# Rescheduling the batch pipeline: the last diagonal block and its degrees move into the next pass, with a shared turn plan and a half-by-half output drain

A Trainium2 kernel in raw Bass, reviewed for correctness before it was run.

## The reference

~~~python
import numpy as np
import jax
import jax.numpy as jnp
def _softmax(x, axis=-1):
    return jax.nn.softmax(x, axis=axis)
def _gelu(x):
    return jax.nn.gelu(x, approximate=True)
def _silu(x):
    return jax.nn.silu(x)
def _sigmoid(x):
    return jax.nn.sigmoid(x)
def _layernorm(x, axis=-1, eps=1e-05):
    m = jnp.mean(x, axis=axis, keepdims=True)
    v = jnp.var(x, axis=axis, keepdims=True)
    return (x - m) / jnp.sqrt(v + eps)
def _scatter_add(tgt, idx, src, axis=0):
    return tgt.at[idx].add(src)
def _segment_sum(src, seg, n):
    return jax.ops.segment_sum(src, seg, n)
kernel_name = 'mk_adj_resnorm_d1_adj_r2_c9d2d6'
def setup_inputs(seed: int=0):
    np.random.seed(seed)
    _w = jnp.asarray
    def _rec_inputs():
        import jax
        import jax.numpy as jnp
        _gk = jax.random.key(seed)
        x = -0.000929 + 1 * jax.random.normal(jax.random.fold_in(_gk, 1), (8, 2048, 64), jnp.float32)
        _a = jax.random.bernoulli(jax.random.fold_in(_gk, 2), 0.00390625, (8, 2048, 2048))
        _a = jnp.logical_or(_a, jnp.swapaxes(_a, -1, -2))
        _a = jnp.logical_or(_a, jnp.eye(2048, dtype=bool))
        _af = _a.astype(jnp.float32)
        _af = _af * jax.random.uniform(jax.random.fold_in(_gk, 3), (8, 2048, 2048), jnp.float32, 0.05, 1)
        adj = _af
        return (x, adj)
    x, adj = _rec_inputs()
    def _L0_gnn_setup():
        import jax, jax.numpy as jnp
        import numpy as np
        B, N, C, R = (4, 2048, 64, 16)
        EPS = 1e-12
        key = jax.random.key(seed)
        k_x, k_w, k_u = jax.random.split(key, 3)
        x = jax.random.normal(k_x, (B, N, C), dtype=jnp.float32)
        W = jax.random.uniform(k_w, (B, N, N), dtype=jnp.float32)
        U = 0.01 * jax.random.normal(k_u, (N, R), dtype=jnp.float32)
        w_scale = jnp.asarray(1.0, dtype=jnp.float32)
        return {'x': x, 'W': W, 'U': U, 'w_scale': w_scale}
    _L0_gnn_all = _L0_gnn_setup()
    _L0_gnn_in = {k: v for k, v in _L0_gnn_all.items() if k in ('U', 'w_scale')}
    del _L0_gnn_all
    return {'x': x, 'adj': adj, 'L0_gnn_U': _L0_gnn_in['U'], 'L0_gnn_w_scale': _L0_gnn_in['w_scale']}
def reference(x, adj, L0_gnn_U, L0_gnn_w_scale):
    import jax
    import jax.numpy as jnp
    def _L0_gnn_ref(x, W, U, w_scale):
        import jax, jax.numpy as jnp
        import numpy as np
        B, N, C, R = (4, 2048, 64, 16)
        EPS = 1e-12
        Ws = 0.5 * (W + jnp.swapaxes(W, -1, -2))
        A = jax.nn.sigmoid(U @ U.T)
        K = Ws * A[None, :, :]
        deg = jnp.maximum(K.sum(axis=-1), EPS)
        d = jax.lax.rsqrt(deg)
        K = K * d[:, :, None] * d[:, None, :]
        return w_scale * jnp.einsum('bnm,bmc->bnc', K, x)
    x = _layernorm(x + _L0_gnn_ref(x, adj, L0_gnn_U, L0_gnn_w_scale), axis=-1)
    return x
_drawn_inputs = setup_inputs
def setup_inputs(seed=0):
    import zlib
    import numpy as np
    out = dict(_drawn_inputs(seed))
    spreads = {}
    factors = {'L0_gnn_U': 64.0}
    for name, (base, spread) in spreads.items():
        noise = np.random.default_rng([zlib.crc32(name.encode()), seed]).standard_normal(out[name].shape)
        drawn = base * np.exp(spread * noise) if base else spread * noise
        out[name] = jnp.asarray(drawn.astype(out[name].dtype))
    for name, factor in factors.items():
        out[name] = (out[name] * factor).astype(out[name].dtype)
    return out
~~~

## The kernel before

This version passed the check below.

~~~python
import concourse.bass as bass
from concourse import mybir
from contextlib import ExitStack
def graph_conv_norm(nc: bass.Bass, x: bass.AP, adj: bass.AP, U: bass.AP, w_scale: bass.AP, out: bass.AP):
    fp32 = mybir.dt.float32
    ALU = mybir.AluOpType
    ACT = mybir.ActivationFunctionType
    AX = mybir.AxisListType
    B, N, C = x.shape
    R = U.shape[1]
    P = 128
    NT = N // P
    S = 4
    SQ = S * P
    HALF = SQ // 2
    EPS_DEG = 1e-12
    EPS_LN = 1e-5
    STEPS = [(I, J) for I in range(S) for J in range(I, S)]
    NS = len(STEPS)
    ROWS = [(s, r) for s in range(NS) for r in range(S)]
    SUMS = len(ROWS)
    MIRROR_AT = {}
    for s, r in ROWS:
        if r or STEPS[s][0] != STEPS[s][1]:
            MIRROR_AT[s, r] = len(MIRROR_AT)
    MIRRORS = len(MIRROR_AT)
    LAG = 10
    LAG_K = 6
    BEATS = SUMS + LAG + LAG_K
    def at_beat(t, lag):
        return ROWS[t - lag] if 0 <= t - lag < SUMS else None
    A_AT, a_cols = {}, 0
    for s, (I, J) in enumerate(STEPS):
        for r in range(S):
            A_AT[s, r] = a_cols
            a_cols += SQ - r * P if I == J else SQ
    adj_v = adj.rearrange("b (i r p) m -> b i p r m", r=S, p=P)
    x_v = x.rearrange("b (t p) c -> b p t c", p=P)
    out_v = out.rearrange("b (t p) c -> b p t c", p=P)
    U_v = U.rearrange("(t p) r -> p t r", p=P)
    ctx = ExitStack()
    with ctx:
        def sb(name, shape):
            return ctx.enter_context(nc.sbuf_tensor(name, shape, fp32))
        def sem(name):
            return ctx.enter_context(nc.semaphore(name))
        K = sb("K", [P, S, S, S, SQ])
        A = sb("A", [P, a_cols])
        work = sb("work", [P, 2 * NT * C])
        xs = work[:, 0:NT * C].rearrange("p (t c) -> p t c", c=C)
        yT = work[:, 0:NT * C]
        z = work[:, NT * C:2 * NT * C].rearrange("p (t c) -> p t c", c=C)
        UT = work[:, 0:N]
        Un = A[:, a_cols - NT * R:a_cols].rearrange("p (t r) -> p t r", r=R)
        Us = K[:, S - 1, S - 1, :, :].rearrange("p a (b q) -> p (a b) q", q=P)
        ident = sb("ident", [P, P])
        part = sb("part", [P, NT, S + 1])
        deg2 = sb("deg2", [P, NT])
        deg = sb("deg", [P, NT])
        root = sb("root", [P, NT])
        inv = sb("inv", [P, NT])
        nwt = sb("nwt", [P, NT])
        d = sb("d", [P, NT])
        dw = sb("dw", [P, NT])
        wsc = sb("wsc", [P, 1])
        wsh = sb("wsh", [P, 1])
        zsum = sb("zsum", [P, NT])
        nmean = sb("nmean", [P, NT])
        zsq = sb("zsq", [P, NT])
        var = sb("var", [P, NT])
        rstd = sb("rstd", [P, NT])
        acc = ctx.enter_context(nc.psum_tensor("acc", [P, S * HALF], fp32))
        psT = ctx.enter_context(nc.psum_tensor("psT", [P, 2, SQ], fp32))
        psM = ctx.enter_context(nc.psum_tensor("psM", [P, 2, SQ], fp32))
        psY = ctx.enter_context(nc.psum_tensor("psY", [P, NT * C], fp32))
        outer_bank = [psY[:, 0:SQ], psY[:, SQ:2 * SQ], acc[:, 0:SQ], acc[:, SQ:2 * SQ]]
        w_in = [[[sem(f"w_in_{I}{J}{r}") for r in range(S)] for J in range(S)] for I in range(S)]
        u_in = sem("u_in")
        s_in = sem("s_in")
        x_in = sem("x_in")
        r_in = sem("r_in")
        out_done = sem("out_done")
        zeros = sem("zeros")
        ident_ready = sem("ident_ready")
        part_zero = sem("part_zero")
        u_spread = sem("u_spread")
        ut_ready = sem("ut_ready")
        ut_copied = sem("ut_copied")
        uu_ready = sem("uu_ready")
        a_ready = sem("a_ready")
        wt_ready = sem("wt_ready")
        sum_done = sem("sum_done")
        k_up = sem("k_up")
        kt_ready = sem("kt_ready")
        k_low = sem("k_low")
        deg_step = sem("deg_step")
        deg_ready = sem("deg_ready")
        root_ready = sem("root_ready")
        xs_ready = sem("xs_ready")
        dw_ready = sem("dw_ready")
        product_done = sem("product_done")
        yT_ready = sem("yT_ready")
        y_ready = sem("y_ready")
        z_ready = sem("z_ready")
        nmean_ready = sem("nmean_ready")
        centred = sem("centred")
        zsq_ready = sem("zsq_ready")
        var_ready = sem("var_ready")
        std_ready = sem("std_ready")
        ln_step = sem("ln_step")
        rstd_ready = sem("rstd_ready")
        norm_done = sem("norm_done")
        block = ctx.enter_context(nc.Block())
        @block.sync
        def _(sp):
            def load(b, I, J, r):
                sp.dma_start(K[:, I, J, r, :], adj_v[b, I, :, r, J * SQ:(J + 1) * SQ]).then_inc(w_in[I][J][r], 16)
            def load_step(b, s, first):
                I, J = STEPS[s]
                for r in range(S):
                    if not first:
                        sp.wait_ge(product_done, (b - 1) * SUMS + s * S + r + 1)
                    load(b, J, I, r)
                if I != J:
                    for r in range(S):
                        load(b, I, J, r)
            sp.dma_start(Un, U_v).then_inc(u_in, 16)
            sp.dma_start(wsc[:, :], w_scale.partition_broadcast(P)).then_inc(s_in, 16)
            for s in range(NS):
                if s == NS - 1:
                    sp.wait_ge(ut_ready, 1)
                load_step(0, s, True)
            sp.wait_ge(uu_ready, SUMS)
            sp.dma_start(xs, x_v[0]).then_inc(x_in, 16)
            with sp.Fori(1, B) as b:
                for s in range(NS):
                    load_step(b, s, False)
                sp.wait_ge(y_ready, b)
                sp.dma_start(xs, x_v[b]).then_inc(x_in, 16)
        @block.tensor
        def _(pe):
            def outer(s):
                I, J = STEPS[s]
                for r in range(S):
                    c0 = r * P if I == J else 0
                    if s:
                        pe.wait_ge(a_ready, (s - 1) * S + r + 1)
                    i = I * S + r
                    nc.tensor.matmul(outer_bank[r][:, 0:SQ - c0], UT[:, i * P:(i + 1) * P],
                                     UT[:, J * SQ + c0:(J + 1) * SQ], start=True, stop=True).then_inc(uu_ready, 1)
            def transpose_w(b, s, r, first):
                I, J = STEPS[s]
                g = s * S + r
                if r == 0:
                    for c in range(S):
                        pe.wait_ge(w_in[J][I][c], 16 * (b + 1))
                if not first or g >= 2:
                    pe.wait_ge(sum_done, b * SUMS + g - 1)
                for c in range(r if I == J else 0, S):
                    last = nc.tensor.transpose(psT[:, g % 2, c * P:(c + 1) * P],
                                               K[:, J, I, c, r * P:(r + 1) * P], ident[:, :])
                last.then_inc(wt_ready, 1)
            def transpose_k(b, s, c, first):
                I, J = STEPS[s]
                if (s, c) not in MIRROR_AT:
                    return
                g = MIRROR_AT[s, c]
                pe.wait_ge(k_up, b * SUMS + s * S + (c if I == J else S))
                if not first or g >= 2:
                    pe.wait_ge(k_low, b * MIRRORS + g - 1)
                for r in range(c if I == J else S):
                    last = nc.tensor.transpose(psM[:, g % 2, r * P:(r + 1) * P],
                                               K[:, I, J, r, c * P:(c + 1) * P], ident[:, :])
                last.then_inc(kt_ready, 1)
            def product(b, s, r):
                I, J = STEPS[s]
                if r == 0:
                    pe.wait_ge(xs_ready, b * S + J + 1)
                for rows, cols in ((I, J), (J, I))[:1 if I == J else 2]:
                    for h in range(2):
                        moving = K[:, rows, cols, r, :].rearrange("p (k h q) -> p k h q", h=2, q=P)[:, :, h, :]
                        into = acc[h * C:(h + 1) * C, cols * HALF:(cols + 1) * HALF]
                        last = nc.tensor.matmul(into.rearrange("p (k q) -> p k q", q=P), xs[:, rows * S + r, :],
                                                moving, start=(s in (0, 2) and rows == 0 and r == 0),
                                                stop=(s == NS - 1 and r == S - 1), skip_group_check=True)
                last.then_inc(product_done, 1)
            def transpose_y(b):
                pe.wait_ge(yT_ready, 2 * (b + 1))
                for q in range(NT // 2):
                    last = nc.tensor.transpose(psY[:, q * P:(q + 1) * P], yT[:, q * P:(q + 1) * P], ident[:, :])
                last.then_inc(y_ready, 1)
            pe.wait_ge(u_spread, 1)
            pe.wait_ge(ident_ready, 1)
            for t in range(NT):
                into = psY if t < NT // 2 else acc
                t0 = t % (NT // 2) * P
                last = nc.tensor.transpose(into[:, t0:t0 + P], Us[:, t, :], ident[:, :])
            last.then_inc(ut_ready, 1)
            pe.wait_ge(ut_copied, 2)
            outer(0)
            for t in range(SUMS + LAG_K):
                if row := at_beat(t, 0):
                    transpose_w(0, *row, True)
                if t % S == 1 and t // S + 1 < NS:
                    outer(t // S + 1)
                if row := at_beat(t, LAG_K):
                    transpose_k(0, *row, True)
            with pe.Fori(1, B) as b:
                for t in range(BEATS):
                    if row := at_beat(t, LAG):
                        transpose_w(b, *row, False)
                    if row := at_beat(t, 0):
                        product(b - 1, *row)
                    if row := at_beat(t, LAG + LAG_K):
                        transpose_k(b, *row, False)
                    if t == SUMS + 1:
                        transpose_y(b - 1)
            for row in ROWS:
                product(B - 1, *row)
            transpose_y(B - 1)
        @block.vector
        def _(dve):
            def sum_row(b, s, r):
                I, J = STEPS[s]
                g, c0 = s * S + r, r * P if I == J else 0
                dve.wait_ge(w_in[I][J][r], 16 * (b + 1))
                dve.wait_ge(wt_ready, b * SUMS + g + 1)
                row = K[:, I, J, r, c0:SQ]
                nc.vector.tensor_tensor(row, psT[:, g % 2, c0:SQ], row, ALU.add).then_inc(sum_done, 1)
            def times_a(b, s, r, first):
                I, J = STEPS[s]
                g, c0 = s * S + r, r * P if I == J else 0
                dve.wait_ge(sum_done, b * SUMS + g + 1)
                if first:
                    dve.wait_ge(a_ready, g + 1)
                row = K[:, I, J, r, c0:SQ]
                nc.vector.scalar_tensor_tensor(row, row, 1.0, A[:, A_AT[s, r]:A_AT[s, r] + SQ - c0], ALU.mult, ALU.mult,
                                               accum_out=part[:, I * S + r, J:J + 1]).then_inc(k_up, 1)
            def build(b, t, first):
                if row := at_beat(t, 0):
                    sum_row(b, *row)
                if row := at_beat(t, 1):
                    times_a(b, *row, first)
            def rsqrt(square, root_in, to, done, step, at):
                nc.vector.reciprocal(inv[:, :], root_in).then_inc(step, 1)
                dve.wait_ge(step, at + 1)
                nc.vector.tensor_tensor(nwt[:, :], inv[:, :], inv[:, :], ALU.mult).then_inc(step, 1)
                dve.wait_ge(step, at + 2)
                nc.vector.scalar_tensor_tensor(nwt[:, :], nwt[:, :], -0.5, square, ALU.mult, ALU.mult).then_inc(step, 1)
                dve.wait_ge(step, at + 3)
                nc.vector.scalar_tensor_tensor(to, nwt[:, :], 1.5, inv[:, :], ALU.add, ALU.mult).then_inc(done, 1)
            def scale_x(b):
                dve.wait_ge(k_up, (b + 1) * SUMS)
                dve.wait_ge(k_low, (b + 1) * MIRRORS)
                nc.vector.reduce_sum(deg2[:, :], part[:, :, :], AX.X).then_inc(deg_step, 1)
                dve.wait_ge(deg_step, 5 * b + 1)
                nc.vector.tensor_scalar(deg[:, :], deg2[:, :], 0.5, EPS_DEG, ALU.mult, ALU.max).then_inc(deg_ready, 1)
                dve.wait_ge(root_ready, b + 1)
                rsqrt(deg[:, :], root[:, :], d[:, :], deg_step, deg_step, 5 * b + 1)
                dve.wait_ge(deg_step, 5 * b + 5)
                dve.wait_ge(x_in, 16 * (b + 1))
                for I in range(S):
                    rows = xs[:, I * S:(I + 1) * S, :]
                    nc.vector.tensor_tensor(rows, rows, d[:, I * S:(I + 1) * S].unsqueeze(2).to_broadcast([P, S, C]),
                                            ALU.mult).then_inc(xs_ready, 1)
            def scale_y(b):
                nc.vector.tensor_scalar(dw[:, :], d[:, :], wsh[:, 0:1], None, ALU.mult).then_inc(dw_ready, 1)
            def residual(b):
                dve.wait_ge(y_ready, b + 1)
                dve.wait_ge(r_in, 16 * (b + 1))
                dve.wait_ge(dw_ready, b + 1)
                for t in range(NT):
                    last = nc.vector.scalar_tensor_tensor(z[:, t, :], psY[:, t * C:(t + 1) * C], dw[:, t:t + 1],
                                                          z[:, t, :], ALU.mult, ALU.add, accum_out=zsum[:, t:t + 1])
                last.then_inc(z_ready, 1)
                dve.wait_ge(z_ready, b + 1)
                nc.vector.tensor_scalar(nmean[:, :], zsum[:, :], -1.0 / C, None, ALU.mult).then_inc(nmean_ready, 1)
            def deviation(b):
                dve.wait_ge(zsq_ready, b + 1)
                nc.vector.tensor_scalar(var[:, :], zsq[:, :], 1.0 / C, EPS_LN, ALU.mult, ALU.add).then_inc(var_ready, 1)
                dve.wait_ge(std_ready, b + 1)
                rsqrt(var[:, :], zsum[:, :], rstd[:, :], rstd_ready, ln_step, 3 * b)
            nc.vector.memset(part[:, :, S:S + 1], 0.0).then_inc(part_zero, 1)
            nc.vector.memset(Us[:, :, R:P], 0.0)
            dve.wait_ge(u_in, 16)
            nc.vector.tensor_copy(Us[:, :, 0:R], Un).then_inc(u_spread, 1)
            dve.wait_ge(s_in, 16)
            nc.vector.tensor_scalar(wsh[:, :], wsc[:, :], 0.5, None, ALU.mult)
            dve.wait_ge(ut_ready, 1)
            for h, src in enumerate((psY, acc)):
                nc.vector.tensor_copy(UT[:, h * N // 2:(h + 1) * N // 2], src[:, :]).then_inc(ut_copied, 1)
            for t in range(SUMS + 1):
                build(0, t, True)
            scale_x(0)
            scale_y(0)
            with dve.Fori(1, B) as b:
                for t in range(SUMS + 1):
                    build(b, t, False)
                scale_x(b)
                residual(b - 1)
                scale_y(b)
                deviation(b - 1)
            residual(B - 1)
            deviation(B - 1)
        @block.scalar
        def _(act):
            def sigmoid(s, r):
                I, J = STEPS[s]
                g, n = s * S + r, SQ - r * P if I == J else SQ
                act.wait_ge(uu_ready, g + 1)
                nc.scalar.activation(A[:, A_AT[s, r]:A_AT[s, r] + n], outer_bank[r][:, 0:n],
                                     ACT.Sigmoid).then_inc(a_ready, 1)
            def mirror(b, s, c):
                I, J = STEPS[s]
                if (s, c) not in MIRROR_AT:
                    return
                g, n, at = MIRROR_AT[s, c], c * P if I == J else SQ, S if I == J else I
                act.wait_ge(kt_ready, b * MIRRORS + g + 1)
                nc.scalar.activation(K[:, J, I, c, 0:n], psM[:, g % 2, 0:n], ACT.Copy,
                                     accum_out=part[:, J * S + c, at:at + 1]).then_inc(k_low, 1)
            def drain_y(b):
                act.wait_ge(product_done, (b + 1) * SUMS)
                for h in range(2):
                    nc.scalar.copy(yT[:, h * SQ:(h + 1) * SQ], acc[:, h * SQ:(h + 1) * SQ]).then_inc(yT_ready, 1)
            def squares(b):
                act.wait_ge(centred, b + 1)
                for t in range(NT):
                    last = nc.scalar.activation(psY[:, t * C:(t + 1) * C], z[:, t, :], ACT.Square,
                                                accum_out=zsq[:, t:t + 1])
                last.then_inc(zsq_ready, 1)
            def root_of_deg(b):
                act.wait_ge(deg_ready, b + 1)
                nc.scalar.activation(root[:, :], deg[:, :], ACT.Sqrt).then_inc(root_ready, 1)
            def root_of_var(b):
                act.wait_ge(var_ready, b + 1)
                nc.scalar.activation(zsum[:, :], var[:, :], ACT.Sqrt).then_inc(std_ready, 1)
            act.wait_ge(part_zero, 1)
            for r in range(S):
                sigmoid(0, r)
            for t in range(SUMS + LAG_K):
                if t % S == 1 and t // S + 1 < NS:
                    for r in range(S):
                        sigmoid(t // S + 1, r)
                if row := at_beat(t, LAG_K):
                    mirror(0, *row)
            root_of_deg(0)
            with act.Fori(1, B) as b:
                for t in range(BEATS):
                    if t == SUMS:
                        drain_y(b - 1)
                    if row := at_beat(t, LAG + LAG_K):
                        mirror(b, *row)
                root_of_deg(b)
                squares(b - 1)
                root_of_var(b - 1)
            drain_y(B - 1)
            squares(B - 1)
            root_of_var(B - 1)
        @block.gpsimd
        def _(pool):
            def normalise(b):
                pool.wait_ge(z_ready, b + 1)
                pool.wait_ge(nmean_ready, b + 1)
                nc.gpsimd.tensor_tensor(z, z, nmean[:, :].unsqueeze(2).to_broadcast([P, NT, C]),
                                        ALU.add).then_inc(centred, 1)
                pool.wait_ge(centred, b + 1)
                pool.wait_ge(zsq_ready, b + 1)
                pool.wait_ge(rstd_ready, b + 1)
                nc.gpsimd.tensor_tensor(z, z, rstd[:, :].unsqueeze(2).to_broadcast([P, NT, C]),
                                        ALU.mult).then_inc(norm_done, 1)
                pool.wait_ge(norm_done, b + 1)
            nc.gpsimd.memset(ident[:, :], 0.0).then_inc(zeros, 1)
            pool.wait_ge(zeros, 1)
            nc.gpsimd.affine_select(out=ident[:, :], in_=ident[:, :], compare_op=ALU.not_equal, fill=1.0, base=0,
                                    pattern=[[-1, P]], channel_multiplier=1).then_inc(ident_ready, 1)
            pool.wait_ge(uu_ready, SUMS)
            pool.dma_start(z, x_v[0]).then_inc(r_in, 16)
            with pool.Fori(1, B) as b:
                normalise(b - 1)
                pool.wait_ge(w_in[S - 1][S - 1][S - 1], 16 * (b + 1))
                pool.dma_start(out_v[b - 1], z).then_inc(out_done, 16)
                pool.wait_ge(out_done, 16 * b)
                pool.dma_start(z, x_v[b]).then_inc(r_in, 16)
            normalise(B - 1)
            pool.dma_start(out_v[B - 1], z).then_inc(out_done, 16)
            pool.wait_ge(out_done, 16 * B)
_INS = ["x", "adj", "L0_gnn_U", "L0_gnn_w_scale"]
_OUT = ((8, 2048, 64), "float32")
def kernel(**inputs):
    import numpy as _np
    import concourse.bacc as _bacc
    from concourse import mybir as _mybir
    from concourse.bass_utils import run_bass_kernel_spmd as _run
    nc = _bacc.Bacc("TRN2", target_bir_lowering=False, num_devices=1)
    arrays, args = {}, []
    for name in _INS:
        a = _np.ascontiguousarray(inputs[name])
        arrays[f"in_{name}_dram"] = a
        args.append(nc.dram_tensor(f"in_{name}_dram", a.shape, _mybir.dt.from_np(a.dtype), kind="ExternalInput").ap())
    shape, dtype = _OUT
    args.append(nc.dram_tensor("out_dram", shape, _mybir.dt.from_np(_np.dtype(dtype)), kind="ExternalOutput").ap())
    graph_conv_norm(nc, *args)
    r = _run(nc, [arrays], core_ids=[0])
    return r.results[0]["out_dram"]
~~~

## The change

The change overlaps one batch's products with the next batch's kernel build more tightly. The last step, block (3,3), is built at the start of the following pass, so degrees and scaling of x split into an early part (row groups 0 to 2) and a late part (row group 3), and products can begin before the whole matrix is ready. One `plan` function gives PE and ACT the same sorted order of products, builds, mirrors and output transposes. The accumulator is drained one bank at a time through a small dedicated `yT`, and ACT reloads `xs` as soon as the products are done.

~~~diff
--- before.py
+++ after.py
@@ -23,13 +23,28 @@
     for s, r in ROWS:
         if r or STEPS[s][0] != STEPS[s][1]:
             MIRROR_AT[s, r] = len(MIRROR_AT)
     MIRRORS = len(MIRROR_AT)
-    LAG = 10
-    LAG_K = 6
-    BEATS = SUMS + LAG + LAG_K
-    def at_beat(t, lag):
-        return ROWS[t - lag] if 0 <= t - lag < SUMS else None
+    EARLY = SUMS - S
+    BUILD_AT, BUILD_RATE = 9.5, 0.95
+    LATE_AT = 0.5
+    MIRROR_LAG = 6
+    NORM_ROW = 8
+    HALF_DONE = 27
+    def plan(products, builds, late):
+        turns = []
+        if products:
+            turns += [(g, 1, "product", -1, g) for g in range(SUMS)]
+            turns += [(HALF_DONE + 2.5, 3, "transpose_y", -1, 0), (SUMS + 1.5, 3, "transpose_y", -1, 1)]
+        if late:
+            turns += [(LATE_AT + g - EARLY, 0, "build", -1, g) for g in range(EARLY, SUMS)]
+            turns += [(LATE_AT + g + MIRROR_LAG - EARLY, 2, "mirror", -1, g) for g in range(EARLY - MIRROR_LAG, SUMS)]
+        if builds:
+            at, rate = (BUILD_AT, BUILD_RATE) if products else (0, 1)
+            turns += [(at + rate * g, 0, "build", 0, g) for g in range(EARLY)]
+            turns += [(at + rate * (g + MIRROR_LAG), 2, "mirror", 0, g) for g in range(EARLY - MIRROR_LAG)]
+        turns = [turn for turn in sorted(turns) if turn[2] != "mirror" or ROWS[turn[4]] in MIRROR_AT]
+        return [(kind, back, g) for *_, kind, back, g in turns]
     A_AT, a_cols = {}, 0
     for s, (I, J) in enumerate(STEPS):
         for r in range(S):
             A_AT[s, r] = a_cols
@@ -47,13 +62,13 @@
         K = sb("K", [P, S, S, S, SQ])
         A = sb("A", [P, a_cols])
         work = sb("work", [P, 2 * NT * C])
         xs = work[:, 0:NT * C].rearrange("p (t c) -> p t c", c=C)
-        yT = work[:, 0:NT * C]
         z = work[:, NT * C:2 * NT * C].rearrange("p (t c) -> p t c", c=C)
         UT = work[:, 0:N]
         Un = A[:, a_cols - NT * R:a_cols].rearrange("p (t r) -> p t r", r=R)
         Us = K[:, S - 1, S - 1, :, :].rearrange("p a (b q) -> p (a b) q", q=P)
+        yT = sb("yT", [P, SQ])
         ident = sb("ident", [P, P])
         part = sb("part", [P, NT, S + 1])
         deg2 = sb("deg2", [P, NT])
         deg = sb("deg", [P, NT])
@@ -134,10 +149,8 @@
             sp.dma_start(xs, x_v[0]).then_inc(x_in, 16)
             with sp.Fori(1, B) as b:
                 for s in range(NS):
                     load_step(b, s, False)
-                sp.wait_ge(y_ready, b)
-                sp.dma_start(xs, x_v[b]).then_inc(x_in, 16)
         @block.tensor
         def _(pe):
             def outer(s):
                 I, J = STEPS[s]
@@ -161,10 +174,8 @@
                                                K[:, J, I, c, r * P:(r + 1) * P], ident[:, :])
                 last.then_inc(wt_ready, 1)
             def transpose_k(b, s, c, first):
                 I, J = STEPS[s]
-                if (s, c) not in MIRROR_AT:
-                    return
                 g = MIRROR_AT[s, c]
                 pe.wait_ge(k_up, b * SUMS + s * S + (c if I == J else S))
                 if not first or g >= 2:
                     pe.wait_ge(k_low, b * MIRRORS + g - 1)
@@ -183,13 +194,26 @@
                         last = nc.tensor.matmul(into.rearrange("p (k q) -> p k q", q=P), xs[:, rows * S + r, :],
                                                 moving, start=(s in (0, 2) and rows == 0 and r == 0),
                                                 stop=(s == NS - 1 and r == S - 1), skip_group_check=True)
                 last.then_inc(product_done, 1)
-            def transpose_y(b):
-                pe.wait_ge(yT_ready, 2 * (b + 1))
-                for q in range(NT // 2):
-                    last = nc.tensor.transpose(psY[:, q * P:(q + 1) * P], yT[:, q * P:(q + 1) * P], ident[:, :])
+            def transpose_y(b, h):
+                pe.wait_ge(yT_ready, 2 * b + h + 1)
+                for q in range(S):
+                    last = nc.tensor.transpose(psY[:, h * SQ + q * P:h * SQ + (q + 1) * P],
+                                               yT[:, q * P:(q + 1) * P], ident[:, :])
                 last.then_inc(y_ready, 1)
+            def run_pass(b, first, products, builds, late):
+                for kind, back, g in plan(products, builds, late):
+                    if kind == "product":
+                        product(b + back, *ROWS[g])
+                    elif kind == "transpose_y":
+                        transpose_y(b + back, g)
+                    elif kind == "mirror":
+                        transpose_k(b + back, *ROWS[g], first)
+                    else:
+                        transpose_w(b + back, *ROWS[g], first)
+                        if first and g % S == 1 and g // S + 1 < NS:
+                            outer(g // S + 1)
             pe.wait_ge(u_spread, 1)
             pe.wait_ge(ident_ready, 1)
             for t in range(NT):
                 into = psY if t < NT // 2 else acc
@@ -197,28 +221,12 @@
                 last = nc.tensor.transpose(into[:, t0:t0 + P], Us[:, t, :], ident[:, :])
             last.then_inc(ut_ready, 1)
             pe.wait_ge(ut_copied, 2)
             outer(0)
-            for t in range(SUMS + LAG_K):
-                if row := at_beat(t, 0):
-                    transpose_w(0, *row, True)
-                if t % S == 1 and t // S + 1 < NS:
-                    outer(t // S + 1)
-                if row := at_beat(t, LAG_K):
-                    transpose_k(0, *row, True)
+            run_pass(0, True, False, True, False)
             with pe.Fori(1, B) as b:
-                for t in range(BEATS):
-                    if row := at_beat(t, LAG):
-                        transpose_w(b, *row, False)
-                    if row := at_beat(t, 0):
-                        product(b - 1, *row)
-                    if row := at_beat(t, LAG + LAG_K):
-                        transpose_k(b, *row, False)
-                    if t == SUMS + 1:
-                        transpose_y(b - 1)
-            for row in ROWS:
-                product(B - 1, *row)
-            transpose_y(B - 1)
+                run_pass(b, False, True, True, True)
+            run_pass(B, False, True, False, True)
         @block.vector
         def _(dve):
             def sum_row(b, s, r):
                 I, J = STEPS[s]
@@ -235,39 +243,46 @@
                     dve.wait_ge(a_ready, g + 1)
                 row = K[:, I, J, r, c0:SQ]
                 nc.vector.scalar_tensor_tensor(row, row, 1.0, A[:, A_AT[s, r]:A_AT[s, r] + SQ - c0], ALU.mult, ALU.mult,
                                                accum_out=part[:, I * S + r, J:J + 1]).then_inc(k_up, 1)
-            def build(b, t, first):
-                if row := at_beat(t, 0):
-                    sum_row(b, *row)
-                if row := at_beat(t, 1):
-                    times_a(b, *row, first)
-            def rsqrt(square, root_in, to, done, step, at):
-                nc.vector.reciprocal(inv[:, :], root_in).then_inc(step, 1)
+            def build(b, g0, g1, first):
+                for g in range(g0, g1 + 1):
+                    if g < g1:
+                        sum_row(b, *ROWS[g])
+                    if g > g0:
+                        times_a(b, *ROWS[g - 1], first)
+            def rsqrt(square, root_in, to, cols, done, step, at):
+                r, n = inv[:, cols], nwt[:, cols]
+                nc.vector.reciprocal(r, root_in).then_inc(step, 1)
                 dve.wait_ge(step, at + 1)
-                nc.vector.tensor_tensor(nwt[:, :], inv[:, :], inv[:, :], ALU.mult).then_inc(step, 1)
+                nc.vector.tensor_tensor(n, r, r, ALU.mult).then_inc(step, 1)
                 dve.wait_ge(step, at + 2)
-                nc.vector.scalar_tensor_tensor(nwt[:, :], nwt[:, :], -0.5, square, ALU.mult, ALU.mult).then_inc(step, 1)
+                nc.vector.scalar_tensor_tensor(n, n, -0.5, square, ALU.mult, ALU.mult).then_inc(step, 1)
                 dve.wait_ge(step, at + 3)
-                nc.vector.scalar_tensor_tensor(to, nwt[:, :], 1.5, inv[:, :], ALU.add, ALU.mult).then_inc(done, 1)
-            def scale_x(b):
-                dve.wait_ge(k_up, (b + 1) * SUMS)
-                dve.wait_ge(k_low, (b + 1) * MIRRORS)
-                nc.vector.reduce_sum(deg2[:, :], part[:, :, :], AX.X).then_inc(deg_step, 1)
-                dve.wait_ge(deg_step, 5 * b + 1)
-                nc.vector.tensor_scalar(deg[:, :], deg2[:, :], 0.5, EPS_DEG, ALU.mult, ALU.max).then_inc(deg_ready, 1)
-                dve.wait_ge(root_ready, b + 1)
-                rsqrt(deg[:, :], root[:, :], d[:, :], deg_step, deg_step, 5 * b + 1)
-                dve.wait_ge(deg_step, 5 * b + 5)
-                dve.wait_ge(x_in, 16 * (b + 1))
-                for I in range(S):
+                nc.vector.scalar_tensor_tensor(to, n, 1.5, r, ALU.add, ALU.mult).then_inc(done, 1)
+            def scale_x(b, late):
+                I0, I1 = (S - 1, S) if late else (0, S - 1)
+                cols = slice(I0 * S, I1 * S)
+                dve.wait_ge(k_up, b * SUMS + (SUMS if late else EARLY))
+                dve.wait_ge(k_low, b * MIRRORS + (MIRRORS if late else MIRROR_AT[NS - 3, S - 1] + 1))
+                nc.vector.reduce_sum(deg2[:, cols], part[:, cols, :], AX.X).then_inc(deg_step, 1)
+                at = 10 * b + 5 * late
+                dve.wait_ge(deg_step, at + 1)
+                nc.vector.tensor_scalar(deg[:, cols], deg2[:, cols], 0.5, EPS_DEG, ALU.mult,
+                                        ALU.max).then_inc(deg_ready, 1)
+                dve.wait_ge(root_ready, 2 * b + late + 1)
+                rsqrt(deg[:, cols], root[:, cols], d[:, cols], cols, deg_step, deg_step, at + 1)
+                dve.wait_ge(deg_step, at + 5)
+                if not late:
+                    dve.wait_ge(x_in, 16 * (b + 1))
+                for I in range(I0, I1):
                     rows = xs[:, I * S:(I + 1) * S, :]
                     nc.vector.tensor_tensor(rows, rows, d[:, I * S:(I + 1) * S].unsqueeze(2).to_broadcast([P, S, C]),
                                             ALU.mult).then_inc(xs_ready, 1)
             def scale_y(b):
                 nc.vector.tensor_scalar(dw[:, :], d[:, :], wsh[:, 0:1], None, ALU.mult).then_inc(dw_ready, 1)
             def residual(b):
-                dve.wait_ge(y_ready, b + 1)
+                dve.wait_ge(y_ready, 2 * (b + 1))
                 dve.wait_ge(r_in, 16 * (b + 1))
                 dve.wait_ge(dw_ready, b + 1)
                 for t in range(NT):
                     last = nc.vector.scalar_tensor_tensor(z[:, t, :], psY[:, t * C:(t + 1) * C], dw[:, t:t + 1],
@@ -278,9 +293,20 @@
             def deviation(b):
                 dve.wait_ge(zsq_ready, b + 1)
                 nc.vector.tensor_scalar(var[:, :], zsq[:, :], 1.0 / C, EPS_LN, ALU.mult, ALU.add).then_inc(var_ready, 1)
                 dve.wait_ge(std_ready, b + 1)
-                rsqrt(var[:, :], zsum[:, :], rstd[:, :], rstd_ready, ln_step, 3 * b)
+                rsqrt(var[:, :], zsum[:, :], rstd[:, :], slice(0, NT), rstd_ready, ln_step, 3 * b)
+            def run_pass(b, norm):
+                build(b - 1, EARLY, SUMS, False)
+                scale_x(b - 1, True)
+                if norm:
+                    residual(b - 2)
+                scale_y(b - 1)
+                build(b, 0, NORM_ROW, False)
+                if norm:
+                    deviation(b - 2)
+                build(b, NORM_ROW, EARLY, False)
+                scale_x(b, False)
             nc.vector.memset(part[:, :, S:S + 1], 0.0).then_inc(part_zero, 1)
             nc.vector.memset(Us[:, :, R:P], 0.0)
             dve.wait_ge(u_in, 16)
             nc.vector.tensor_copy(Us[:, :, 0:R], Un).then_inc(u_spread, 1)
@@ -288,19 +314,19 @@
             nc.vector.tensor_scalar(wsh[:, :], wsc[:, :], 0.5, None, ALU.mult)
             dve.wait_ge(ut_ready, 1)
             for h, src in enumerate((psY, acc)):
                 nc.vector.tensor_copy(UT[:, h * N // 2:(h + 1) * N // 2], src[:, :]).then_inc(ut_copied, 1)
-            for t in range(SUMS + 1):
-                build(0, t, True)
-            scale_x(0)
-            scale_y(0)
-            with dve.Fori(1, B) as b:
-                for t in range(SUMS + 1):
-                    build(b, t, False)
-                scale_x(b)
-                residual(b - 1)
-                scale_y(b)
-                deviation(b - 1)
+            build(0, 0, EARLY, True)
+            scale_x(0, False)
+            dve.wait_ge(a_ready, SUMS)
+            run_pass(1, False)
+            with dve.Fori(2, B) as b:
+                run_pass(b, True)
+            build(B - 1, EARLY, SUMS, False)
+            scale_x(B - 1, True)
+            residual(B - 2)
+            scale_y(B - 1)
+            deviation(B - 2)
             residual(B - 1)
             deviation(B - 1)
         @block.scalar
         def _(act):
@@ -311,50 +337,59 @@
                 nc.scalar.activation(A[:, A_AT[s, r]:A_AT[s, r] + n], outer_bank[r][:, 0:n],
                                      ACT.Sigmoid).then_inc(a_ready, 1)
             def mirror(b, s, c):
                 I, J = STEPS[s]
-                if (s, c) not in MIRROR_AT:
-                    return
                 g, n, at = MIRROR_AT[s, c], c * P if I == J else SQ, S if I == J else I
                 act.wait_ge(kt_ready, b * MIRRORS + g + 1)
                 nc.scalar.activation(K[:, J, I, c, 0:n], psM[:, g % 2, 0:n], ACT.Copy,
                                      accum_out=part[:, J * S + c, at:at + 1]).then_inc(k_low, 1)
-            def drain_y(b):
-                act.wait_ge(product_done, (b + 1) * SUMS)
-                for h in range(2):
-                    nc.scalar.copy(yT[:, h * SQ:(h + 1) * SQ], acc[:, h * SQ:(h + 1) * SQ]).then_inc(yT_ready, 1)
+            def drain_y(b, h):
+                act.wait_ge(product_done, b * SUMS + (SUMS if h else HALF_DONE + 1))
+                if h:
+                    act.wait_ge(y_ready, 2 * b + 1)
+                nc.scalar.copy(yT[:, :], acc[:, h * SQ:(h + 1) * SQ]).then_inc(yT_ready, 1)
             def squares(b):
                 act.wait_ge(centred, b + 1)
                 for t in range(NT):
                     last = nc.scalar.activation(psY[:, t * C:(t + 1) * C], z[:, t, :], ACT.Square,
                                                 accum_out=zsq[:, t:t + 1])
                 last.then_inc(zsq_ready, 1)
-            def root_of_deg(b):
-                act.wait_ge(deg_ready, b + 1)
-                nc.scalar.activation(root[:, :], deg[:, :], ACT.Sqrt).then_inc(root_ready, 1)
+            def root_of_deg(b, late):
+                cols = slice((S - 1) * S, NT) if late else slice(0, (S - 1) * S)
+                act.wait_ge(deg_ready, 2 * b + late + 1)
+                nc.scalar.activation(root[:, cols], deg[:, cols], ACT.Sqrt).then_inc(root_ready, 1)
             def root_of_var(b):
                 act.wait_ge(var_ready, b + 1)
                 nc.scalar.activation(zsum[:, :], var[:, :], ACT.Sqrt).then_inc(std_ready, 1)
+            def run_pass(b, first, products, builds, late, norm):
+                for kind, back, g in plan(products, builds, late):
+                    if kind == "mirror":
+                        mirror(b + back, *ROWS[g])
+                        if back and g == SUMS - 1:
+                            root_of_deg(b - 1, True)
+                            if norm:
+                                squares(b - 2)
+                                root_of_var(b - 2)
+                    elif kind == "product" and g == HALF_DONE:
+                        drain_y(b - 1, 0)
+                    elif kind == "product" and g == SUMS - 1:
+                        act.wait_ge(product_done, b * SUMS)
+                        if builds:
+                            act.dma_start(xs, x_v[b]).then_inc(x_in, 16)
+                        drain_y(b - 1, 1)
+                    elif kind == "build" and first and g % S == 1 and g // S + 1 < NS:
+                        for r in range(S):
+                            sigmoid(g // S + 1, r)
+                if builds:
+                    root_of_deg(b, False)
             act.wait_ge(part_zero, 1)
             for r in range(S):
                 sigmoid(0, r)
-            for t in range(SUMS + LAG_K):
-                if t % S == 1 and t // S + 1 < NS:
-                    for r in range(S):
-                        sigmoid(t // S + 1, r)
-                if row := at_beat(t, LAG_K):
-                    mirror(0, *row)
-            root_of_deg(0)
-            with act.Fori(1, B) as b:
-                for t in range(BEATS):
-                    if t == SUMS:
-                        drain_y(b - 1)
-                    if row := at_beat(t, LAG + LAG_K):
-                        mirror(b, *row)
-                root_of_deg(b)
-                squares(b - 1)
-                root_of_var(b - 1)
-            drain_y(B - 1)
+            run_pass(0, True, False, True, False, False)
+            run_pass(1, False, True, True, True, False)
+            with act.Fori(2, B) as b:
+                run_pass(b, False, True, True, True, True)
+            run_pass(B, False, True, False, True, True)
             squares(B - 1)
             root_of_var(B - 1)
         @block.gpsimd
         def _(pool):
@@ -374,14 +409,13 @@
             nc.gpsimd.affine_select(out=ident[:, :], in_=ident[:, :], compare_op=ALU.not_equal, fill=1.0, base=0,
                                     pattern=[[-1, P]], channel_multiplier=1).then_inc(ident_ready, 1)
             pool.wait_ge(uu_ready, SUMS)
             pool.dma_start(z, x_v[0]).then_inc(r_in, 16)
-            with pool.Fori(1, B) as b:
-                normalise(b - 1)
-                pool.wait_ge(w_in[S - 1][S - 1][S - 1], 16 * (b + 1))
-                pool.dma_start(out_v[b - 1], z).then_inc(out_done, 16)
-                pool.wait_ge(out_done, 16 * b)
-                pool.dma_start(z, x_v[b]).then_inc(r_in, 16)
+            with pool.Fori(0, B - 1) as b:
+                normalise(b)
+                pool.dma_start(out_v[b], z).then_inc(out_done, 16)
+                pool.wait_ge(out_done, 16 * (b + 1))
+                pool.dma_start(z, x_v[b + 1]).then_inc(r_in, 16)
             normalise(B - 1)
             pool.dma_start(out_v[B - 1], z).then_inc(out_done, 16)
             pool.wait_ge(out_done, 16 * B)
 _INS = ["x", "adj", "L0_gnn_U", "L0_gnn_w_scale"]
~~~

## The check

The check is the build for the chip, then a run in the instruction-level simulator with its race detector on. The run must end, and the outputs must be finite and agree with the reference within bounds. The ways it can end:

A. it passes
B. a data race: two accesses to the same memory (SBUF, PSUM or DRAM) that nothing orders, a PSUM bank conflict among them
C. a semaphore race: a wait that different increments can meet, or an increment or clear that is not ordered with a wait and can change what the wait sees
D. deadlock or hang: instructions wait on each other for ever, whether the build finds the cycle, the simulator stops, or the run times out
E. NaN or inf turns up in an output or on the way
F. wrong values: finite, but they differ from the reference by more than the check allows
G. a read of memory that was never written or still holds another tile's data, or an access out of bounds
H. the build refuses the kernel: no space, an operand or instruction that the hardware rules do not allow, or a check of the builder such as low-precision accumulation
I. the chip stops the program with an error

## The review, before the run

**Constants.** There are ten steps, `SUMS` = 40 and `EARLY` = 36. `MIRRORS` = 36, because row 0 of each diagonal step has no mirror. Steps 0 to 9 are (0,0), (0,1), (0,2), (0,3), (1,1), (1,2), (1,3), (2,2), (2,3), (3,3).

**k_low, the place that deserves the least trust.** The early `scale_x` waits on `MIRROR_AT[NS - 3, S - 1] + 1`, which is the mirror of row (7,3).
- Mirrors per step are 3, 4, 4, 4, 3, 4, 4, 3, so `MIRROR_AT[7,3]` = 28. For batch 0 the wait is `k_low >= 29`.
- The build part of the plan issues mirrors only for `g in range(EARLY - MIRROR_LAG)`, that is g = 0 to 29. Removing the unmirrored g = 0, 16 and 28 leaves 27.
- Rows g = 30 and 31 are (7,2) and (7,3). They belong to the `late` list, `range(EARLY - MIRROR_LAG, SUMS)`, which runs in the next pass.

Each engine at the end of pass 0:
- DVE finishes `build(0, 0, EARLY, True)` and enters `scale_x(0, False)`. `k_up` reaches 36, but `k_low` stands at 27 and 29 is wanted.
- ACT ends `run_pass(0, ...)` with `root_of_deg(0, False)`, which waits for `deg_ready >= 1`. DVE gives that only after its `k_low` wait. ACT's late mirrors come after this in its program.
- PE enters pass 1. The first sorted turn is the product at time 0, ahead of the late build and mirror at 0.5. `product(0, 0, 0)` waits for `xs_ready >= 1`, and only `scale_x` raises `xs_ready`. `transpose_k` for g = 30 stands behind it.

No other instruction raises `k_low`, `deg_ready` or `xs_ready`. The cycle is closed twice, through PE and through ACT, so moving `LATE_AT` below zero would not free it. The mirrors of step 7 need `MIRROR_LAG` at most 4, or a split that does not require them. The early degrees really do need these two mirrors, since they fill column `S` of `part` for row group 2. Lowering the wait would therefore be wrong as well.

**Checked and found sound:**
- Pass 0 on PE and ACT: the sorted order reproduces the old one, and `outer(1..9)` come at g = 1, 5, ..., 33. `uu_ready` and `a_ready` both reach 40.
- `acc`: after g = 27, the end of step (1,3), only columns 2 and 3 are written. ACT thus drains bank 0 while PE writes bank 1. Later products on PE follow `transpose_y`, which waited on `yT_ready`.
- `yT`: the second half waits `y_ready >= 2*b+1`. The next batch's first half follows its `product_done`, which PE raises after the previous `transpose_y(…, 1)`.
- `psY`: `squares(b-2)` precedes `drain_y(b-1, 0)` on ACT, and `transpose_y` waits on that drain.
- `xs`: the reload waits `product_done >= b * SUMS`. `x_in` increments stay ordered across the move from SP to ACT.
- K reload: a step's build begins at 9.5 + 3.8s, after its last product at 4s + 3, so PE does not wait there on its own later work.
- `deg_step`: five increments per half, ten per batch, matching `10 * b + 5 * late`. `deg_ready` and `root_ready` count two per batch.
- `residual(b-2)` asks `y_ready >= 2*(b-1)`, met in the pass before.
- `z`: the pool loop stores, waits for the store, then reloads. The dropped `w_in` wait ordered nothing that is needed.

**Space.** K takes 128 KiB, A 68 KiB, `work` 8 KiB and `yT` 2 KiB. With the small tensors the sum is about 212,600 bytes. The Trainium skill, "SBUF — State Buffer", gives about 208 KiB usable per partition (212,992 bytes), so it fits by a few hundred bytes. Heavier padding could make the build refuse it.

**Numerics.** The arithmetic is unchanged, only split by columns.

A 2%, B 1%, C 1%, D 91%, E 0.5%, F 0.5%, G 0.5%, H 3%, I 0.5%.

Forecast: D

## The result

The version deadlocked.

~~~text
DeadlockException: Deadlock detected!
simulate(): machine quiescent with 31 timeline(s) still parked — deadlock:
  core 0 I-1022: parked on DeviceAcquire { device: Engine { engine: PE, component: WAIT_STAGE }, role: OTHER, parts: DeviceParts { mask: 65535, mode: 0 } }
  core 0 I-1022: parked on SemWait { wait: SyncWait { sync_type: semaphore, id: 185, ant_name: Some("xs_ready"), wait_mode: sem_ge_reg, wait_value: None, wait_reg: Some("PE_tmp_1019") }, receive_overhead_ns: 29 }
  core 0 I-1023: parked on DeviceAcquire { device: Engine { engine: PE, component: WAIT_STAGE }, role: OTHER, parts: DeviceParts { mask: 65535, mode: 0 } }
  core 0 I-1025: parked on DeviceAcquire { device: Engine { engine: PE, component: WAIT_STAGE }, role: OTHER, parts: DeviceParts { mask: 65535, mode: 0 } }
  core 0 I-2199: parked on SemWait { wait: SyncWait { sync_type: semaphore, id: 181, ant_name: Some("k_low"), wait_mode: sem_ge_imm, wait_value: Some(29), wait_reg: None }, receive_overhead_ns: 7 }
  core 0 I-2201: parked on DeviceAcquire { device: Engine { engine: DVE, component: WAIT_STAGE }, role: OTHER, parts: DeviceParts { mask: 65535, mode: 0 } }
  core 0 I-2203: parked on DeviceAcquire { device: Engine { engine: DVE, component: WAIT_STAGE }, role: OTHER, parts: DeviceParts { mask: 65535, mode: 0 } }
  core 0 I-2205: parked on DeviceAcquire { device: Engine { engine: DVE, component: WAIT_STAGE }, role: OTHER, parts: DeviceParts { mask: 65535, mode: 0 } }
  core 0 I-2207: parked on DeviceAcquire { device: Engine { engine: DVE, component: WAIT_STAGE }, role: OTHER, parts: DeviceParts { mask: 65535, mode: 0 } }
  core 0 I-2209: parked on DeviceAcquire { device: Engine { engine: DVE, component: WAIT_STAGE }, role: OTHER, parts: DeviceParts { mask: 65535, mode: 0 } }
  core 0 I-2211: parked on DeviceAcquire { device: Engine { engine: DVE, component: WAIT_STAGE }, role: OTHER, parts: DeviceParts { mask: 65535, mode: 0 } }
  core 0 I-3102: parked on SemWait { wait: SyncWait { sync_type: semaphore, id: 183, ant_name: Some("deg_ready"), wait_mode: sem_ge_imm, wait_value: Some(1), wait_reg: None }, receive_overhead_ns: 8 }
  core 0 I-3104: parked on DeviceAcquire { device: Engine { engine: Activation, component: WAIT_STAGE }, role: OTHER, parts: DeviceParts { mask: 65535, mode: 0 } }
  core 0 I-3106: parked on DeviceAcquire { device: Engine { engine: Activation, component: WAIT_STAGE }, role: OTHER, parts: DeviceParts { mask: 65535, mode: 0 } }
[cut]
~~~

## The repair

A later version passed the same check. Against the failing version:

~~~diff
--- before.py
+++ after.py
@@ -37,11 +37,11 @@
             turns += [(HALF_DONE + 2.5, 3, "transpose_y", -1, 0), (SUMS + 1.5, 3, "transpose_y", -1, 1)]
         if late:
             turns += [(LATE_AT + g - EARLY, 0, "build", -1, g) for g in range(EARLY, SUMS)]
-            turns += [(LATE_AT + g + MIRROR_LAG - EARLY, 2, "mirror", -1, g) for g in range(EARLY - MIRROR_LAG, SUMS)]
+            turns += [(LATE_AT + g + MIRROR_LAG - EARLY, 2, "mirror", -1, g) for g in range(EARLY - S, SUMS)]
         if builds:
             at, rate = (BUILD_AT, BUILD_RATE) if products else (0, 1)
             turns += [(at + rate * g, 0, "build", 0, g) for g in range(EARLY)]
-            turns += [(at + rate * (g + MIRROR_LAG), 2, "mirror", 0, g) for g in range(EARLY - MIRROR_LAG)]
+            turns += [(at + rate * (g + MIRROR_LAG), 2, "mirror", 0, g) for g in range(EARLY - S)]
         turns = [turn for turn in sorted(turns) if turn[2] != "mirror" or ROWS[turn[4]] in MIRROR_AT]
         return [(kind, back, g) for *_, kind, back, g in turns]
     A_AT, a_cols = {}, 0
~~~

## Which parts matter

Each of these was run through the same check:

- only the part of the repair at lines 40 to 40 (from `turns += [(LATE_AT + g + MIRROR_LAG - EARLY, 2, "mirror", -1, g) for g`) of the failing version: deadlocked, as before
- only the part of the repair at lines 44 to 44 (from `turns += [(at + rate * (g + MIRROR_LAG), 2, "mirror", 0, g) for g in r`) of the failing version: failed with a data race ("PsumBankConflict: PSUM bank conflict (core 0): PE WRITE(psM) and the earlier Activation READ(psM) both use PSUM bank 5, partitions 0-31, and nothing orders them: the earlier instruction is Activation instruction #71 and engine PE is only synchronized with Activation instructions through #70. Two engines may not access one 2048-byte PSUM bank within the same 32-partition quadrant at the same time, reads included and whether or not their bytes overlap (here partitions 0-127 on Activation and 0-127 on PE): the bank is one single-ported RAM per partition and")

## Why

**Fault.** Two places disagree about how many mirrors the early half contains.

- `scale_x` waits for `MIRROR_AT[NS - 3, S - 1] + 1`, the mirror of row (7,3). Steps 0 to 7 hold 3, 4, 4, 4, 3, 4, 4 and 3 mirrors, 29 in all. For batch 0 it therefore wants `k_low` at 29.
- `plan` issues early mirrors only for `g in range(EARLY - MIRROR_LAG)`, which is g = 0 to 29. Less the unmirrored g = 0, 16 and 28, that is 27. Rows g = 30 and 31, which are (7,2) and (7,3), fall into `range(EARLY - MIRROR_LAG, SUMS)`, the late list of the next pass.

`MIRROR_LAG` already delays a mirror inside the sorted order. Here it was also used to divide the mirrors between passes, while the wait divides them by step.

**Order on each engine.**

- DVE: in `scale_x(0, False)` the `k_low` wait stands before `reduce_sum`, before the `deg_ready` increment and before the `xs_ready` increments. `k_low` stops at 27.
- ACT: `root_of_deg(0, False)` closes `run_pass(0, ...)`. The mirrors of g = 30 and 31 come after it, in `run_pass(1, ...)`.
- PE: in the first trip of the loop the turn `(0, 1, "product", -1, 0)` sorts ahead of the g = 30 mirror, whose time is 0.5 + 30 + 6 − 36 = 0.5. So `product(0, 0, 0)` and its `xs_ready` wait precede that `transpose_k`.

DVE waits for two mirrors. ACT holds them behind a `deg_ready` wait, and PE holds their transposes behind an `xs_ready` wait. DVE gives both of those only after its own wait. The dump shows the three: `k_low` with `Some(29)`, `deg_ready` with `Some(1)`, and `xs_ready` on PE.

**Repair.** Both lists are now cut at `EARLY - S` = 32, the start of step 8. The early list issues g = 0 to 31, 29 mirrors, which is the number waited for. The late list issues the other seven. `MIRROR_LAG` stays 6 as a delay only.

The runs of parts show that both lines are needed.

- Line 40 alone shortens the late list. The early count stays 27, so it deadlocks as before, and rows 30 and 31 are now in neither list.
- Line 44 alone brings the early count to 29, and the run gets past the deadlock. But g = 30 and 31 now stand in both lists. In the next pass both engines issue mirror index 27 again on `psM[:, 1]`. ACT's repeat waits for `kt_ready` at 28 and PE's repeated `transpose_k` waits for `k_low` at 26; both counts are already exceeded, so neither repeat waits for the other. PE may then write while ACT reads the repeated mirror, which fits the reported conflict on `psM`.

The reported instruction number fits this. ACT has 40 sigmoids, 29 mirrors and one `root_of_deg` before the repeat, which makes the repeat #71. PE is synchronized through #70, the root, by way of DVE. The way the tool numbers instructions is not shown, so this part is an inference.

The repair is a cure. The wait of 29 is needed, because step 7 writes column `S` of `part` for row group 2, which the early `reduce_sum` reads. The repaired version passes with that wait unchanged. The smaller `yT`, the `xs` load on ACT and the pool loop are untouched by the repair.

**Not settled.** The failing run stopped in its first pass over the products, and the dump is cut. The counts fall short by two in later batches too, but no run reached them.

## On a chip

A chip would hang as well: the three waits are ordinary semaphore waits, and each increment that could still meet one of them stands behind one of the three. This rests on the code and on the Trainium skill, "Debugging Trainium Hangs", which lists an unsatisfiable set of semaphore waits as a cause of kernel hangs; no chip run is shown.

## The review in hindsight

The review was right, in the letter and in the mechanism. The deciding step was to count both sides of one wait: "For batch 0 the wait is `k_low >= 29`" against "leaves 27" for the early list. It then placed each engine's next wait in program order and asked who could still raise `k_low`, `deg_ready` or `xs_ready`. The dump names those three semaphores, with 29 and 1 as the review had them.

It also rejected lowering the wait, because of column `S` of `part` for row group 2, and the repair keeps that wait. Of its suggestion of a `MIRROR_LAG` of at most 4, the value 4 gives the same cut at 32, but was not run. A smaller value would not do, by the code: at 3, an off-diagonal step's first `transpose_k` stands on PE ahead of the next step's first `transpose_w`, which DVE's `sum_row` needs before the `times_a` that this `transpose_k` waits for. The repair instead separated the cut from the lag.

The doubt about SBUF space did not come true: the build reached the simulator, and the repaired version passes with the same buffers.

## What to carry to other kernels

When a software pipeline is cut between passes, count the increments issued before the cut and compare them with the constant that the wait at the cut asks for. A lag that delays work inside a pass should not also decide which pass owns the work. When two lists split one range, check that every item is in exactly one: with the early list left too short the kernel deadlocked, and with two items in both lists a PSUM bank conflict followed, because counts that assume one issue per item no longer protect the buffer.
